# A change to a kernel

A Trainium2 kernel in raw Bass. Each change is traced through the code before it is run; then its result is given, and at the end why.

## The inputs

From the reference program:

~~~python
kernel_name = 'mk_cond_seq_d2_seqx_r8_5b48ae'
~~~

The reference program's inputs, by name, type and shape:

~~~text
x: float32 [32, 128, 128]
cond_1024: float32 [32, 128]
mask_BxSxSx11_ik0: int32 [32, 128, 128, 11]
L0_cond_W_mod: float32 [128, 768]
L0_cond_b_mod: float32 [768]
L0_cond_W_qkv: float32 [128, 3072]
L0_cond_W_out: float32 [1024, 128]
L0_cond_b_out: float32 [128]
L0_cond_W1: float32 [128, 512]
L0_cond_b1: float32 [512]
L0_cond_W2: float32 [512, 128]
L0_cond_b2: float32 [128]
L1_cond_W_self: float32 [128, 256]
L1_cond_b_self: float32 [128]
L1_cond_w_bias: float32 [11]
L1_cond_b_bias: float32 []
L1_cond_Wq: float32 [2, 128, 128]
L1_cond_bq: float32 [2, 128]
L1_cond_Wk: float32 [2, 128, 128]
L1_cond_bk: float32 [2, 128]
L1_cond_Wout: float32 [2, 16, 8, 128]
L1_cond_bout: float32 [2, 128]
~~~

## The kernel

This version passes the check below. Parts that the changes do not touch are left out, as marked.

~~~python
import numpy as np
import concourse.bass as bass
from concourse import mybir
from contextlib import ExitStack
B, T, D = 32, 128, 128
PAIRS = B // 2
HEADS, DH = 16, 64
INNER = HEADS * DH
CHUNKS = INNER // 128
MLP = 512
MCH = MLP // 128
EPS = 1e-5
QSCALE = DH ** -0.5
NG = 20
L = 11
GH, GD = 16, 8
GSCALE = float(GD) ** -0.5
NEG = -9000000000000000.0
COLS = 8
BM = 2 * NG
ROWCH = B * NG // 128
# ... lines 22 to 27 left out
class Kept:
    pass
# ... lines 30 to 32 left out
        self.parts = parts
class Step:
    def __init__(self, half, par):
        self.half, self.par, self.n = half, par, half * 2 + par
def zero_wait(eng, s, value):
    if not isinstance(value, int) or value > 0:
        eng.wait_ge(s, value)
KEPT = 12
def setup_phase(nc, g, a, ctx):
    def sb(name, shape, dt=F32):
        return ctx.enter_context(nc.sbuf_tensor(name, shape, dt))
    def sem(name):
        return ctx.enter_context(nc.semaphore(name))
# ... lines 46 to 102 left out
    def gpsimd(pool):
        pool.memset(g.ident[:], 0.0).then_inc(ident_steps, 1)
        pool.wait_ge(ident_steps, 1)
        pool.affine_select(out=g.ident[:], in_=g.ident[:], compare_op=ALU.not_equal, fill=1.0, base=0,
                           pattern=[[-1, 128]], channel_multiplier=1).then_inc(ident_steps, 1)
        small = [(b2T[:], a["b2T"]), (b_outT[:], a["b_out"].rearrange("(p o) -> p o", o=1))]
        for dst, src in small:
            pool.dma_start(dst, src).then_inc(small_loaded, 16)
# ... lines 111 to 115 left out
    def scalar(act):
        act.wait_ge(cond_loaded, 16)
        act.activation(sigT[:], cT[:], ACT.Exp, scale=-1.0).then_inc(sig_exp, 1)
# ... lines 119 to 132 left out
    def save_columns(dve, part):
        dve.wait_ge(cols_ready, 1)
        dve.wait_ge(b_modT_loaded, 16)
        for n, j in list(enumerate(COL_OF))[part]:
# ... lines 137 to 164 left out
    def multiply_identity(pe, count):
        for n in range(count):
            pe.matmul(g.bank[2][:, 0:128], g.ident[:], g.ident[:], start=True, stop=True)
    def tensor(pe):
        pe.wait_ge(ident_steps, 2)
        multiply_identity(pe, WARM)
        pe.wait_ge(silu_steps, 3)
        pe.wait_ge(wmod_loaded, 16)
        for n, j in enumerate(COL_OF):
            last = pe.matmul(col_ps[:, n, :], w_mod[:, j, :], siluT[:], start=True, stop=True)
        last.then_inc(cols_ready, 1)
# ... lines 176 to 178 left out
    def wait_high(pe, steps):
        pe.wait_ge(hi_ready, steps)
# ... lines 181 to 188 left out
def edge_phase(nc, g, ctx):
    def sem(name):
        return ctx.enter_context(nc.semaphore(name))
    TS = T // PAIRS
    CELLS = BM + ROWCH * TS
    raw = g.early[:, 0:CELLS * L].bitcast(I32).rearrange("p (r l) -> p r l", l=L)
    val = g.early[:, CELLS * L:2 * CELLS * L].rearrange("p (r l) -> p r l", l=L)
    off = g.early[:, 0:PAIRS * BM]
# ... lines 197 to 201 left out
    sums_turned = sem("e_sums_turned")
# ... lines 203 to 206 left out
    LOADS = 1 + ROWCH
    def sums_of(i, which):
        at = bass.ds(i * TS, TS) if not isinstance(i, int) else slice(i * TS, i * TS + TS)
        return g.sums[:, which].rearrange("p (j t) -> p j t", j=CELLS // TS)[:, :, at]
    def load(sp, i):
        toks = bass.ds(i * TS, TS) if not isinstance(i, int) else slice(i * TS, i * TS + TS)
        sp.dma_start(raw[:, 0:BM, :].rearrange("p r l -> p (r l)"),
                     adj_p[i][:, :, 0:NG, :].rearrange("b t m l -> t b (m l)")).then_inc(cells_loaded, 16)
        for c in range(ROWCH):
            dst = raw[:, BM + c * TS:BM + c * TS + TS, :].rearrange("p t l -> p (t l)")
# ... lines 217 to 228 left out
                           ALU.mult).then_inc(cells_weighted, 1)
    def sum_labels(dve, i):
        dve.wait_ge(cells_weighted, i + 1)
# ... lines 232 to 243 stand in the diff
        dve.tensor_scalar(off, g.sums[:, 0, first], 0.0, NEG, ALU.is_le, ALU.mult).then_inc(off_made, 1)
        dve.wait_ge(off_made, 1)
        dve.scalar_tensor_tensor(out=off, in0=g.sums[:, 1, first], scalar=g.b_bias[:], in1=off,
                                 op0=ALU.add, op1=ALU.add).then_inc(off_made, 1)
        dve.wait_ge(off_made, 2)
        dve.tensor_copy(g.sums[:, 0, first].rearrange("p (i j k) -> p i j k", i=PAIRS, k=TS),
                        off.rearrange("p (j i k) -> p i j k", i=PAIRS, k=TS)).then_inc(g.edges_made, 1)
    def make_turned_bias(dve):
        first = slice(0, PAIRS * BM)
        by_row = lambda t, m: t.rearrange("p (r m) -> p r m", m=m)
        from_rows = lambda bank: [(by_row(bank[:, 0:4 * T], MAIN), slice(0, MAIN)),
                                  (by_row(bank[:, 4 * T:5 * T], REST), slice(MAIN, NG))]
        dve.wait_ge(g.edges_made, 1)
        dve.wait_ge(sums_turned, 1)
        for src, at in from_rows(g.bank[0]):
# ... lines 259 to 264 stand in the diff
                                            op1=ALU.add)
        last.then_inc(g.edges_made, 1)
    return Programs(load=load, wait_raw_free=wait_raw_free, cast=cast, sum_cells=sum_cells, weigh=weigh, sum_labels=sum_labels,
                    turn_sums=turn_sums, make_bias=make_bias,
                    make_turned_bias=make_turned_bias)
def attention_phase(nc, g, ctx, setup, ffn, graph, edges):
    def sb(name, shape, dt=F32):
        return ctx.enter_context(nc.sbuf_tensor(name, shape, dt))
    def sem(name):
        return ctx.enter_context(nc.semaphore(name))
    x_in = sb("x_in", [128, 2, D])
    x_res = sb("x_res", [128, 2, D])
    gate_cols = sb("gate_cols", [128, 2, 2])
# ... lines 278 to 296 left out
    s_ps = [g.bank[n][:].rearrange("p (e j k) -> p e j k", e=2, j=4) for n in range(2)]
    t_ps = [g.bank[2][:, 512 * n:512 * n + 512] for n in range(2)]
    proj_ps = [g.bank[3][:, 512 * n:512 * n + 512] for n in range(2)]
    last_pT = [pT, g.wide[:, CHUNKS * 2 * T:CHUNKS * 2 * T + 8 * T].rearrange("p (m t) -> p m t", m=8)]
    last_ps = [t_ps[0], proj_ps[0]]
    TURNED, WEIGHTED = (1, 2, 5, 6), (3, 4, 7, 8)
# ... lines 303 to 313 left out
    gate_cols_ready = sem("gate_cols_ready")
# ... lines 315 to 317 left out
    gated = sem("gated")
# ... lines 319 to 340 left out
    def wait_saved(eng, i, k):
        eng.wait_ge(proj_saved[k % 2], task_count(i, k))
    def wait_bank(eng, i, k):
        zero_wait(eng, proj_saved[k % 2], task_count(i, k) - 1)
    def more(i, k):
        return not isinstance(i, int) or 0 <= i + k < PAIRS
    LAST = PAIRS - 1
    def run_bodies(eng, body, last_body):
        body(0)
        body(1)
        with eng.Fori(2, PAIRS - 2) as i:
            body(i)
        body(PAIRS - 2)
        last_body()
    def load_x(eng, i):
        eng.dma_start(x_in[:], g.x_p[i]).then_inc(x_loaded, 16)
    def load_residual(eng, i):
        eng.dma_start(x_res[:], g.x_p[i]).then_inc(residual_loaded, 16)
    def sync(sp):
        def body(i):
# ... lines 361 to 367 left out
            if more(i, 1):
                edges.parts["wait_raw_free"](sp, i + 1)
                edges.parts["load"](sp, i + 1)
# ... lines 371 to 379 left out
        edges.parts["load"](sp, 0)
# ... lines 381 to 383 left out
        run_bodies(sp, body, last_body)
# ... lines 385 to 427 left out
    def tensor(pe):
        def turn_x(i):
            pe.wait_ge(xhat_ready, i * 2 + 4)
            wait_bank(pe, i, XT)
            for b in range(2):
                last = pe.transpose(proj_ps[0][:, b * T:b * T + T], xhat[:, b, :], g.ident[:])
            last.then_inc(proj_full[0], 1)
        def project_qk(i, k, parts=(None, None)):
            c = (QK0 + QK1).index(k)
            wait_bank(pe, i, k)
            for which in range(2):
                dst = proj_ps[k % 2][:, which * 256:which * 256 + 256]
                cols = slice(which * INNER + c * 128, which * INNER + c * 128 + 128)
                if parts[which] is not None:
                    setup.parts["wait_high"](pe, parts[which] + 1)
                pe.matmul(dst, g.wq_hi[:, cols], xT_hi[:], start=True, stop=False)
                pe.matmul(dst, g.wq_hi[:, cols], xT_lo[:], start=False, stop=False)
                if parts[which] is not None:
                    pe.wait_ge(g.part_split[parts[which]], 1)
# ... lines 447 to 508 left out
        def turn_back(i):
            pe.wait_ge(gated, i)
            for b in range(2):
                last = pe.transpose(proj_ps[1][:, (2 + b) * T:(3 + b) * T], gatedT[:, b, :], g.ident[:])
            last.then_inc(turned_back, 1)
# ... lines 514 to 713 left out
    def vector(dve):
# ... lines 715 to 741 left out
        def row_max(i, unit):
            par = unit % 2
            dve.wait_ge(scores_ready, i * 4 + (unit + 1))
            dve.tensor_reduce(out=neg_max[:, par, :].rearrange("p (e j) -> p e j", e=2), in_=s_ps[par],
                              op=ALU.max, axis=AX.X, negate=True).then_inc(max_ready, 1)
# ... lines 747 to 766 left out
        def gate(i):
            dve.tensor_copy(gate_cols[:], g.modT[:, bass.ds(i * 2 - 2, 2), 6:8]
                            if not isinstance(i, int) else g.modT[:, 2 * i - 2:2 * i, 6:8]
                            ).then_inc(gate_cols_ready, 1)
            dve.wait_ge(gate_cols_ready, i)
# ... lines 772 to 775 left out
            last.then_inc(gated, 1)
        def residual(i):
            dve.wait_ge(residual_loaded, i * 16)
            if not isinstance(i, int) or i > 1:
                dve.wait_ge(x1_stored, (i - 1) * 16)
            dve.wait_ge(turned_back, i)
            flat = lambda t: t[:].rearrange("p b f -> p (b f)")
            dve.tensor_tensor(flat(x1), proj_ps[1][:, 2 * T:4 * T], flat(x_res), ALU.add).then_inc(proj_saved[1], 1)
# ... lines 784 to 822 left out
        def save_last(unit, grp):
            count = LAST * 4 + (unit + 1) if grp else LAST * 8 + TURNED[unit]
            dve.wait_ge(turn_full[grp], count)
# ... lines 826 to 837 left out
        def last_body():
            invert_sums(LAST, 1)
            ffn.parts["moments_first"](dve)
            row_max(LAST, 2)
            save_last(0, 0)
            save_last(0, 1)
            row_max(LAST, 3)
# ... lines 845 to 849 left out
            gate(LAST)
            save_last_oT(0)
            residual(LAST)
# ... lines 853 to 855 left out
            edges.parts["sum_cells"](dve, LAST)
# ... lines 857 to 859 left out
            gate(PAIRS)
            residual(PAIRS)
# ... lines 862 to 864 left out
        def save_first(k, dst):
            dve.wait_ge(proj_full[k % 2], task_count(-1, k))
            dve.tensor_copy(dst, proj_ps[k % 2]).then_inc(proj_saved[k % 2], 1)
        part = setup.parts
        part["make_silu"](dve)
# ... lines 870 to 873 left out
        part["save_columns"](dve, slice(0, 2))
        part["wait_first_columns"](dve)
        modulate(-1)
        part["split"](dve, 0)
        part["save_columns"](dve, slice(2, 6))
        for k in range(2, 4):
            part["split"](dve, k)
        part["save_rows"](dve)
        part["split"](dve, 4)
        ln_moments(1)
        row_max(0, 0)
        dve.wait_ge(ln_stats_made, 6)
        ln_aggregate()
        save_first(V0[0], v[:, 0, 0:512])
        part["split"](dve, 5)
        row_max(0, 1)
        save_first(QK1[2], qk[:, (QK0 + QK1).index(QK1[2])].rearrange("p w b t -> p (w b t)"))
        invert_sums(0, 0)
        ln_apply(1)
        save_first(V0[1], v[:, 1, 0:512])
        part["split_w1"](dve)
        run_bodies(dve, body, last_body)
# ... lines 896 to 900 left out
def step_from(s, k):
    return Step(s.half + (s.par + k) // 2, (s.par + k) % 2)
def more(s, k):
    return not isinstance(s.n, int) or 0 <= s.n + k < PAIRS
def at(s, n):
    return isinstance(s.n, int) and s.n == n
def ffn_phase(nc, g, ctx, graph, edges):
    def sb(name, shape, dt=F32):
        return ctx.enter_context(nc.sbuf_tensor(name, shape, dt))
    def sem(name):
        return ctx.enter_context(nc.semaphore(name))
# ... lines 912 to 923 left out
    gate_cols = sb("f_gate_cols", [128, 2, 2, COLS])
# ... lines 925 to 930 left out
    hid_ps = [g.bank[n][:].rearrange("p (c t) -> p c t", c=MCH) for n in range(2)]
    first_turn_ps, next_turn_ps = g.bank[0][:, 0:2 * T], g.bank[2][:, 0:2 * T]
    back_ps = g.bank[2][:, 512:512 + 2 * D]
    out_ps = [g.bank[3][:, 512 * n:512 * n + 2 * T] for n in range(2)]
    x_loaded, res_loaded = sems("f_x_loaded"), sems("f_res_loaded")
    x2_stored = g.x2_stored
# ... lines 937 to 943 left out
    gate_cols_ready = sem("f_gate_cols_ready")
    turned = sem("f_turned")
    modulated = sem("f_modulated")
    xT_split = sem("f_xT_split")
    hid_full = sem("f_hid_full")
    gelu_done = sem("f_gelu_done")
    out_full = sem("f_out_full")
    gated = sem("f_gated")
# ... lines 952 to 967 stand in the diff
        def load_x(s):
            sp.dma_start(x_in[:, s.par], g.x1_p[s.n]).then_inc(x_loaded[s.par], 16)
        def body(s):
            if more(s, 4):
                sp.wait_ge(xhat_ready, step_from(s, 2).n * 2 + 2)
                if at(step_from(s, 4), PAIRS - 1):
                    sp.wait_ge(g.x1_stored, PAIRS * 16)
                load_x(step_from(s, 4))
        if first:
            sp.wait_ge(g.x1_stored, 2 * 16)
            load_x(Step(0, 0))
            load_x(Step(0, 1))
            return
# ... lines 981 to 987 stand in the diff
        def rstd_of(s):
            pool.wait_ge(meanvar_made, s.n * 2 + 2)
# ... lines 990 to 992 left out
        def store(s):
            pool.wait_ge(x2_ready, s.n + 1)
            pool.dma_start(g.x2_p[s.n], x2[:, s.par]).then_inc(x2_stored[s.par], 16)
        def body(s):
            if more(s, 2) and not at(s, -1):
                rstd_of(step_from(s, 2))
            if more(s, -2):
                store(step_from(s, -2))
                if more(s, 0):
                    if at(s, PAIRS - 1):
                        pool.wait_ge(g.x1_stored, PAIRS * 16)
                    load_res(s)
        if part == "second":
            rstd_of(Step(0, 1))
            return
        if part == "first":
# ... lines 1009 to 1011 left out
            rstd_of(Step(0, 0))
            return
# ... lines 1014 to 1020 stand in the diff
            zero_wait(pe, modulated, s.n)
            for b in range(2):
                last = pe.transpose(turn_ps(s)[:, b * T:b * T + T], xhat[:, b, :], g.ident[:])
            last.then_inc(turned, 1)
        def hidden(s, first):
            if first == 0:
                pe.wait_ge(xT_split, s.n * 2 + 2)
            for c in range(first, first + 2):
                dst, cols = hid_ps[s.par][:, c, :], slice(c * 128, c * 128 + 128)
                pe.matmul(dst, g.w1_hi[:, cols], xT_hi[:], start=True, stop=False)
                pe.matmul(dst, g.w1_hi[:, cols], xT_lo[:], start=False, stop=False)
                last = pe.matmul(dst, g.w1_lo[:, cols], xT_hi[:], start=False, stop=True)
            last.then_inc(hid_full, 1)
        def output(s):
            pe.wait_ge(gelu_done, s.n * 4 + 4)
            zero_wait(pe, gated, s.n - 1)
            for c in range(MCH):
                last = pe.matmul(out_ps[s.par], g.w2[:, c, :], hT[:, s.par, c, :],
                                 start=(c == 0), stop=(c == MCH - 1))
            last.then_inc(out_full, 1)
        def turn_back(s):
            pe.wait_ge(gated, s.n + 1)
            zero_wait(pe, x2_ready, s.n)
            for b in range(2):
                last = pe.transpose(back_ps[:, b * D:b * D + D], gatedT[:, b, :], g.ident[:])
            last.then_inc(turned_back, 1)
        def body(s):
            if more(s, 0):
                hidden(s, 0)
            if more(s, 1):
# ... lines 1051 to 1060 stand in the diff
                output(step_from(s, -1))
# ... lines 1062 to 1074 stand in the diff
    def scalar(act, first=False):
        def gelu(s, first):
            act.wait_ge(hid_full, s.n * 2 + (first // 2 + 1))
            for c in range(first, first + 2):
                act.activation(hT[:, s.par, c, :], hid_ps[s.par][:, c, :], ACT.Gelu,
                               bias=g.b1T[:, c:c + 1]).then_inc(gelu_done, 1)
        def modulate(s):
# ... lines 1082 to 1087 left out
            last.then_inc(modulated, 1)
        def gate(s):
            act.wait_ge(gate_cols_ready, s.n + 1)
            act.wait_ge(out_full, s.n + 1)
            zero_wait(act, turned_back, s.n)
            for b in range(2):
                last = act.activation(gatedT[:, b, :], out_ps[s.par][:, b * T:b * T + T], ACT.Identity,
                                      scale=gate_cols[:, s.par, b, 4:5], bias=gate_cols[:, s.par, b, 5:6])
            last.then_inc(gated, 1)
        def body(s):
            if more(s, 0):
                gelu(s, 0)
            if more(s, 1):
# ... lines 1101 to 1114 stand in the diff
            for b in range(2):
                dve.bn_stats(stats[:, b, :], x_in[:, s.par, b, :]).then_inc(stats_made, 1)
            dve.wait_ge(stats_made, s.n * 2 + 2)
# ... lines 1118 to 1125 left out
        def copy_cols(dst, s, ready):
            at = bass.ds(s.n * 2, 2) if not isinstance(s.n, int) else slice(2 * s.n, 2 * s.n + 2)
            dve.tensor_copy(dst[:, s.par], g.modT[:, at, :]).then_inc(ready, 1)
        def split(s):
            flat = xT[:].rearrange("p b t -> p (b t)")
            dve.wait_ge(modulated, s.n + 1)
# ... lines 1132 to 1135 left out
        def residual(s):
            flat = lambda t: t[:, s.par].rearrange("p b f -> p (b f)")
            dve.wait_ge(res_loaded[s.par], s.half * 16 + 16)
            zero_wait(dve, x2_stored[s.par], s.half * 16)
            dve.wait_ge(turned_back, s.n + 1)
            dve.tensor_tensor(flat(x2), back_ps, flat(x_res), ALU.add).then_inc(x2_ready, 1)
        def sum_rows(s):
            at = bass.ds(s.n * 2, 2) if not isinstance(s.n, int) else slice(2 * s.n, 2 * s.n + 2)
            dve.wait_ge(x2_ready, s.n + 1)
            dve.reduce_sum(g.nonzero[:, at], x2[:, s.par], AX.X).then_inc(g.rows_summed, 1)
        def test_rows(s):
            at = bass.ds(s.n * 2, 2) if not isinstance(s.n, int) else slice(2 * s.n, 2 * s.n + 2)
            dve.wait_ge(g.rows_summed, s.n + 1)
            dve.tensor_scalar(g.nonzero[:, at], g.nonzero[:, at], 0.0, None, ALU.not_equal).then_inc(g.rows_tested, 1)
        def body(s):
            if more(s, 2) and not at(s, -1):
                moments(step_from(s, 2))
            if more(s, 1) and not at(s, 0):
                copy_cols(mod_cols, step_from(s, 1), mod_cols_ready)
            if more(s, -1):
                copy_cols(gate_cols, step_from(s, -1), gate_cols_ready)
            if more(s, -2):
                residual(step_from(s, -2))
            if more(s, 1):
                split(step_from(s, 1))
            if more(s, -2):
                sum_rows(step_from(s, -2))
            if more(s, 2):
                normalise(step_from(s, 2))
            if more(s, -2):
# ... lines 1166 to 1171 stand in the diff
        if part == "normalise":
            normalise(Step(0, 0))
            copy_cols(mod_cols, Step(0, 0), mod_cols_ready)
            moments(Step(0, 1))
            return
        if part == "split":
            split(Step(0, 0))
# ... lines 1179 to 1185 stand in the diff
                    turn_first=lambda pe: tensor(pe, True), modulate_first=lambda act: scalar(act, True),
                    split_first=lambda dve: vector(dve, "split"), moments_first=lambda dve: vector(dve, "moments"),
                    normalise_first=lambda dve: vector(dve, "normalise"),
                    load_gelu=lambda act: load_table(act, ACT.Gelu, tables_loaded))
def graph_phase(nc, g, ctx, edges):
    def sb(name, shape, dt=F32):
        return ctx.enter_context(nc.sbuf_tensor(name, shape, dt))
    def sem(name):
        return ctx.enter_context(nc.semaphore(name))
    def sems(name):
        return [sem(f"{name}{n}") for n in range(2)]
    HC = 128 // NG
    KC = HC * NG
    GCH = -(-GH // HC)
# ... lines 1200 to 1211 left out
    kT = sb("g_kT", [128, 2, 2, NG])
# ... lines 1213 to 1219 left out
    wT = sb("g_wT", [KC, 2, GCH, T])
    r_sum = sb("g_r_sum", [128, 2, 2, GH])
    o = g.late_outputs[:].rearrange("p (s b d f) -> p s b d f", s=2, b=2, d=2)
    o_sum = sb("g_o_sum", [128, 2, D])
# ... lines 1224 to 1232 stand in the diff
    x_loaded, res_loaded, q_row_loaded = sems("g_x_loaded"), sems("g_res_loaded"), sems("g_q_row_loaded")
    y_stored = sems("g_y_stored")
    self_b_ready = sem("g_self_b_ready")
# ... lines 1236 to 1239 left out
    q_full, q_saved = sem("g_q_full"), sem("g_q_saved")
    k_full, k_saved = sem("g_k_full"), sem("g_k_saved")
# ... lines 1242 to 1254 left out
    o_added = sem("g_o_added")
    y_ready = sem("g_y_ready")
    rectified = sem("g_rectified")
# ... lines 1258 to 1274 stand in the diff
    def mask_values(pool):
        pool.memset(v_mask[:], 1.0).then_inc(mask_steps, 1)
        pool.wait_ge(mask_steps, 1)
        steps = 1
        for c in range(GCH):
            heads = min(HC, GH - c * HC)
            part = v_mask[:, c * HC:c * HC + heads, :]
            for base, mult, step_h in ((0, 1, -NG), (NG - 1, -1, NG)):
                pool.affine_select(out=part, in_=part, compare_op=ALU.is_ge, fill=0.0, base=base,
                                   pattern=[[step_h, heads], [0, GD]], channel_multiplier=mult
                                   ).then_inc(mask_steps, 1)
                steps += 1
                pool.wait_ge(mask_steps, steps)
    def set_constants(dve):
        dve.wait_ge(g.kept_loaded, KEPT * 16)
        dve.wait_ge(mask_steps, 1 + 2 * GCH)
# ... lines 1291 to 1297 left out
        dve.tensor_tensor(b_gsum[:], b_gsum[:], g.b_self[:], ALU.add).then_inc(consts_set, 1)
    def sync(sp):
# ... lines 1300 to 1305 left out
        def store(s):
            sp.wait_ge(y_ready, s.n + 1)
            sp.dma_start(g.out_p[s.n], y[:, s.par]).then_inc(y_stored[s.par], 16)
        def body(s):
            if more(s, 4):
                done = step_from(s, 2)
                sp.wait_ge(self_saved, done.n + 1)
                load(step_from(s, 4))
            if more(s, -1):
                store(step_from(s, -1))
                if more(s, 1):
                    load_res(step_from(s, 1))
        for n in range(2):
            sp.wait_ge(g.x2_stored[n], 16)
# ... lines 1320 to 1332 stand in the diff
            pool.tensor_tensor(k_block[:, s.par, b], g.blockmask[:].rearrange("p (h m) -> p h m", h=HALF).unsqueeze(1)
                               .broadcast_to([128, 2, HALF, NG]),
                               kT[:, :, b, :].unsqueeze(2).broadcast_to([128, 2, HALF, NG]),
                               ALU.mult).then_inc(k_block_ready, 1)
# ... lines 1337 to 1348 left out
        def add_output_bias(s):
            zero_wait(pool, o_added, s.n * 2 - 2)
            pool.wait_ge(self_saved, s.n + 1)
            pool.tensor_tensor(self_b[:, s.par], self_nat[:, s.par],
                               b_gsum[:].unsqueeze(1).broadcast_to([128, 2, D]), ALU.add).then_inc(self_b_ready, 1)
        def body(s):
            if more(s, -1):
                sum_outputs(step_from(s, -1))
            if more(s, 1):
                add_output_bias(step_from(s, 1))
            if more(s, -1):
                finish(step_from(s, -1))
# ... lines 1361 to 1373 stand in the diff
        def self_features(s):
            pe.wait_ge(xT_saved, s.n + 1)
            zero_wait(pe, q_saved, s.n)
            for b in range(2):
                last = pe.matmul(turns_ps[:, b * D:b * D + D], xT[:, b * T:b * T + T], g.w_self[:, 0, :],
                                 start=True, stop=True)
            last.then_inc(self_full, 1)
        def turn_self(s):
            pe.wait_ge(self_saved, s.n + 1)
            for b in range(2):
                last = pe.transpose(turns_ps[:, b * T:b * T + T], self_nat[:, s.par, b, :], g.ident[:])
            last.then_inc(selfT_full, 1)
        def keys(s):
# ... lines 1387 to 1397 stand in the diff
                                 selfT[:].rearrange("p b t -> p (b t)"), start=True, stop=True)
            last.then_inc(q_full, 1)
        def values(s, b):
# ... lines 1401 to 1404 left out
        def affinity(s, b):
            if b == 0:
                pe.wait_ge(q_saved, s.n + 1)
# ... lines 1408 to 1415 left out
        def turn_w(s, b):
            pe.wait_ge(exp_done, unit_count(s, b))
            if b == 0 and more(s, 1):
                pe.wait_ge(k_saved, s.n + 2)
            for d in range(2):
                zero_wait(pe, wT_saved[d], unit_count(s, b) - 1)
                flat = w[:, b, d].rearrange("p h m -> p (h m)")
                for c in range(GCH):
                    rows = min(KC, HM - c * KC)
                    last = pe.transpose(wT_ps[d][0:rows, c * T:c * T + T], flat[:, c * KC:c * KC + rows],
                                        g.ident[:])
                last.then_inc(wT_full[d], 1)
        def weights_v(s, b):
            pe.wait_ge(v_saved, unit_count(s, b))
            for d in range(2):
                pe.wait_ge(wT_saved[d], unit_count(s, b))
                for c in range(GCH):
# ... lines 1433 to 1439 left out
        def body(s):
# ... lines 1441 to 1443 left out
            if second and not at(s, -2):
# ... lines 1445 to 1447 left out
            if nxt:
                affinity(step_from(s, 1), 0)
            if here:
                weights_v(s, 0)
            if second and not at(s, -2):
                turn_self(step_from(s, 2))
            if here:
                turn_w(s, 1)
            if more(s, 3):
                turn_x(step_from(s, 3))
            if here:
                values(s, 1)
            if nxt:
                affinity(step_from(s, 1), 1)
            if second:
                keys(step_from(s, 2))
# ... lines 1464 to 1481 stand in the diff
        def save_selfT(s):
            act.wait_ge(selfT_full, s.n + 1)
            zero_wait(act, kv6_ready, s.n)
            act.activation(selfT[:].rearrange("p b t -> p (b t)"), turns_ps[:, 0:2 * T], ACT.Identity,
                           bias=g.b_selfT[:]).then_inc(selfT_saved, 1)
        def copy_keys(s):
            act.wait_ge(selfT_saved, s.n + 1)
            zero_wait(act, v_full, unit_count(step_from(s, -2), 1))
            act.activation(kvT6[:, s.par], selfT[:, :, 0:NG].unsqueeze(2).broadcast_to([128, 2, HC, NG]),
                           ACT.Copy).then_inc(kv6_ready, 1)
        def save_q(s):
            act.wait_ge(q_full, s.n + 1)
            for d in range(2):
                last = act.activation(qT[:, d].rearrange("p b t -> p (b t)"), turns_ps[:, d * 2 * T:d * 2 * T + 2 * T],
                                      ACT.Identity, bias=q_bias[:, d:d + 1], scale=GSCALE)
            last.then_inc(q_saved, 1)
        def save_k(s):
# ... lines 1499 to 1505 stand in the diff
            act.wait_ge(o_added, s.n * 2 + 2)
            act.activation(o_sum[:], o_sum[:], ACT.Relu).then_inc(rectified, 1)
        def weights(s, b):
            act.wait_ge(shifted, unit_count(s, b))
            flat = w[:, b].rearrange("p d h m -> p (d h m)")
            act.activation(flat, flat, ACT.Exp).then_inc(exp_done, 1)
        def save_wT(s, b):
            for d in range(2):
                act.wait_ge(wT_full[d], unit_count(s, b))
                full_rows = HM // KC
                act.activation(wT[:, d, 0:full_rows, :].rearrange("p c t -> p (c t)"),
                               wT_ps[d][0:KC, 0:full_rows * T], ACT.Copy)
                rest = HM - full_rows * KC
                act.activation(wT[0:rest, d, full_rows, :], wT_ps[d][0:rest, full_rows * T:GCH * T],
                               ACT.Copy).then_inc(wT_saved[d], 1)
        def body(s):
            here, nxt, second = more(s, 0), more(s, 1), more(s, 2)
            if here:
                save_wT(s, 0)
                weights(s, 1)
            if more(s, -1):
                rectify(step_from(s, -1))
            if second and not at(s, -2):
                save_selfT(step_from(s, 2))
            if here:
                save_wT(s, 1)
            if more(s, 3):
                save_xT(step_from(s, 3))
            if nxt:
                weights(step_from(s, 1), 0)
            if second:
# ... lines 1537 to 1550 stand in the diff
        def save_self(s):
            dve.wait_ge(g.rows_tested, s.n + 1)
            dve.wait_ge(q_row_loaded[s.par], s.half * 16 + 16)
            zero_wait(dve, self_b_ready, s.n - 1)
            dve.wait_ge(self_full, s.n + 1)
            for b in range(2):
                last = dve.scalar_tensor_tensor(out=self_nat[:, s.par, b, :], in0=q_row[:, s.par, b, :],
                                                scalar=nonzero_row(s, b), in1=turns_ps[:, b * D:b * D + D],
# ... lines 1559 to 1564 left out
        def add_bias(s, b):
            dve.wait_ge(aff_full, unit_count(s, b))
            for half in range(2):
                last = dve.tensor_tensor(aff_ps[b][:, half], aff_ps[b][:, half],
                                         g.sums[:, :, bias_at(s, b)].unsqueeze(2)
                                         .broadcast_to([128, 2, HALF, NG]), ALU.add)
            last.then_inc(biased, 1)
        by_head = lambda t: t.rearrange("p (s h) -> p s h", s=2)
        by_half = lambda t: t.rearrange("p s d h m -> p s (d h) m")
        def row_max(s, b):
            dve.wait_ge(biased, unit_count(s, b))
            dve.reduce_max(by_head(w_max[:, b]), by_half(aff_ps[b]), AX.X).then_inc(max_ready, 1)
        def shift_scores(s, b):
            dve.wait_ge(max_ready, unit_count(s, b))
            dve.tensor_tensor(w[:, b].rearrange("p d (s h) m -> p s d (h m)", s=2),
                              aff_ps[b].rearrange("p s d h m -> p s d (h m)"),
                              w_max[:, b].unsqueeze(2).broadcast_to([128, 2 * GH, NG]),
                              ALU.subtract).then_inc(shifted, 1)
# ... lines 1583 to 1590 left out
        def body(s):
            here, nxt, second = more(s, 0), more(s, 1), more(s, 2)
            if here:
                add_bias(s, 1)
                row_max(s, 1)
# ... lines 1596 to 1598 left out
            if here:
                save_v(s, 0)
                shift_scores(s, 1)
            if second and not at(s, -2):
                save_self(step_from(s, 2))
# ... lines 1604 to 1606 left out
            if nxt:
                add_bias(step_from(s, 1), 0)
                row_max(step_from(s, 1), 0)
            if here:
# ... lines 1611 to 1628 stand in the diff
            return ctx.enter_context(nc.sbuf_tensor(name, shape, dt))
        g = Kept()
        g.rows_d = nc.dram_tensor("rows_scratch", (B, D), F32, kind="Internal").ap()
# ... lines 1632 to 1638 left out
        g.ident = sb("ident", [128, 128])
# ... lines 1640 to 1659 left out
        g.gqk_w = sb("gqk_w", [128, 4, D])
# ... lines 1661 to 1671 left out
        g.x2_stored = [ctx.enter_context(nc.semaphore(f"x2_stored{n}")) for n in range(2)]
        g.early = sb("early", [128, 3 * INNER])
        g.sums = sb("edge_sums", [128, 2, PAIRS * BM + ROWCH * T])
        g.edges_made = ctx.enter_context(nc.semaphore("edges_made"))
        g.wide = sb("wide", [128, CHUNKS * 2 * 2 * T])
        g.bank = [ctx.enter_context(nc.psum_tensor(f"banks{n}", [128, 1024], F32)) for n in range(4)]
        setup = setup_phase(nc, g, a, ctx)
        edges = edge_phase(nc, g, ctx)
        graph = graph_phase(nc, g, ctx, edges)
        ffn = ffn_phase(nc, g, ctx, graph, edges)
        attention = attention_phase(nc, g, ctx, setup, ffn, graph, edges)
        with nc.Block() as block:
            @block.sync
            def _(sp):
                attention.sync(sp)
                ffn.sync(sp, attention.parts["store_last_x1"])
                graph.sync(sp)
            @block.gpsimd
            def _(pool):
                attention.gpsimd(pool)
                ffn.gpsimd(pool)
                graph.gpsimd(pool)
            @block.tensor
            def _(pe):
                attention.tensor(pe)
                ffn.tensor(pe)
                graph.tensor(pe)
            @block.scalar
            def _(act):
                attention.scalar(act)
                ffn.scalar(act)
                graph.scalar(act)
            @block.vector
            def _(dve):
                attention.vector(dve)
                ffn.vector(dve)
                graph.vector(dve)
# ... lines 1709 to 1741 left out
~~~

## The check

Each version is built for the chip and then run in the instruction-level simulator with its race detector on. The run must end, and the outputs must be finite and agree with the reference within bounds. A version can fail by a data race, a semaphore race, a deadlock, NaN or inf, wrong values, a read of memory that it has not written, or a refusal by the build. The simulator fills memory that was never written with NaN and refuses most reads of bytes that still belong to an earlier tile. The race detector takes semaphore waits and drains, with what follows from them, as order. Queue order serves between TensorE's matmuls and transposes, except in the row-tile case below; on another engine it does not order a compute instruction's write after an earlier compute instruction's read, whatever the distance. It also counts as data races, when nothing orders them, two engines on one PSUM bank and 32-partition quadrant, reads included; two matmuls from different row tiles of one tiling mode into one bank and quadrant; and two Pool instructions in which different Q7 cores both read or both write the same 16 partitions, the cores being counted from each operand's start partition. A wait on an engine's compute instruction covers its earlier compute instructions. Most reads of SBUF or PSUM bytes last written under another tensor's name are refused, padding included.

## Change 1, to the kernel above

~~~diff
--- before.py
+++ after.py
@@ -232,12 +232,11 @@
         dve.reduce_sum(sums_of(i, 1), val.rearrange("p (j k) l -> p j k l", k=TS), AX.X).then_inc(labels_summed, 1)
     def wait_raw_free(sp, i):
         sp.wait_ge(cells_cast, i)
-    def turn_sums(pe):
+    def turn_sums(pe, which):
         pe.wait_ge(labels_summed, PAIRS)
-        for which in range(2):
-            for c in range(ROWCH):
-                last = pe.transpose(g.bank[which][:, c * T:c * T + T],
-                                    g.sums[:, which, PAIRS * BM + c * T:PAIRS * BM + c * T + T], g.ident[:])
+        for c in range(ROWCH):
+            last = pe.transpose(g.bank[which][:, c * T:c * T + T],
+                                g.sums[:, which, PAIRS * BM + c * T:PAIRS * BM + c * T + T], g.ident[:])
         last.then_inc(sums_turned, 1)
     def make_bias(dve):
         first = slice(0, PAIRS * BM)
@@ -259,6 +258,7 @@
             last = dve.tensor_scalar(by_row(off, NG)[:, :, at], src, 0.0, NEG, ALU.is_le, ALU.mult)
         last.then_inc(off_made, 1)
         dve.wait_ge(off_made, 3)
+        dve.wait_ge(sums_turned, 2)
         for src, at in from_rows(g.bank[1]):
             last = dve.scalar_tensor_tensor(out=by_row(g.sums[:, 1, first], NG)[:, :, at], in0=src,
                                             scalar=g.b_bias[:], in1=by_row(off, NG)[:, :, at], op0=ALU.add,
@@ -952,16 +952,15 @@
     turned_back = sem("f_turned_back")
     x2_ready = sem("f_x2_ready")
     tables_loaded = sem("f_tables_loaded")
-    def run_bodies(eng, body, start_graph, start=0):
+    def run_bodies(eng, body, start=0, stop=PAIRS + 2):
         for n in range(start, 4):
             body(Step(n // 2, n % 2))
         with eng.Fori(2, PAIRS // 2 - 3) as r:
             body(Step(r, 0))
             body(Step(r, 1))
-        for n in range(PAIRS - 6, PAIRS + 2):
-            if n == PAIRS + 1 and start_graph:
-                start_graph(eng)
+        for n in range(PAIRS - 6, stop):
             body(Step(n // 2, n % 2))
+    pair = lambda n: Step(n // 2, n % 2)
     def turn_ps(s):
         return first_turn_ps if at(s, 0) else next_turn_ps
     def sync(sp, store_last_x1=None, first=False):
@@ -981,7 +980,7 @@
         sp.wait_ge(g.x1_stored, (PAIRS - 1) * 16)
         body(Step(-1, 0))
         store_last_x1(sp)
-        run_bodies(sp, body, None, start=-1)
+        run_bodies(sp, body, start=-1)
     def gpsimd(pool, part=None):
         def load_res(s):
             pool.dma_start(x_res[:, s.par], g.x1_p[s.n]).then_inc(res_loaded[s.par], 16)
@@ -1014,7 +1013,15 @@
         pool.wait_ge(g.x1_stored, (PAIRS - 1) * 16)
         load_res(Step(0, 0))
         load_res(Step(0, 1))
-        run_bodies(pool, body, None)
+        run_bodies(pool, body, stop=PAIRS)
+        begin = graph.parts["pool_steps"](pool)
+        begin.block_keys(pair(0), 0)
+        begin.block_keys(pair(0), 1)
+        begin.add_output_bias(pair(0))
+        store(pair(PAIRS - 2))
+        store(pair(PAIRS - 1))
+        begin.block_keys(pair(1), 0)
+        begin.block_keys(pair(1), 1)
     def tensor(pe, first=False):
         def turn(s):
             pe.wait_ge(xhat_ready, s.n * 2 + 2)
@@ -1051,10 +1058,6 @@
                 turn(step_from(s, 1))
             if more(s, 0):
                 hidden(s, 2)
-            if at(s, PAIRS):
-                output(step_from(s, -1))
-                turn_back(step_from(s, -2))
-                return
             if more(s, -2):
                 turn_back(step_from(s, -2))
             if more(s, -1):
@@ -1062,13 +1065,36 @@
         if first:
             turn(Step(0, 0))
             return
-        def start_graph(pe):
-            pe.wait_ge(gated, PAIRS - 1)
-            graph.parts["turn_first"](pe)
-            pe.wait_ge(gelu_done, PAIRS * 4)
-            edges.parts["turn_sums"](pe)
-            graph.parts["features_first"](pe)
-        run_bodies(pe, body, start_graph)
+        run_bodies(pe, body, stop=PAIRS - 1)
+        begin = graph.parts["tensor_steps"](pe)
+        pe.wait_ge(modulated, PAIRS)
+        begin.turn_x(pair(0))
+        hidden(pair(PAIRS - 1), 0)
+        begin.self_features(pair(0))
+        hidden(pair(PAIRS - 1), 2)
+        turn_back(pair(PAIRS - 3))
+        begin.turn_self(pair(0))
+        pe.wait_ge(gelu_done, (PAIRS - 1) * 4)
+        edges.parts["turn_sums"](pe, 0)
+        pe.wait_ge(gelu_done, PAIRS * 4)
+        edges.parts["turn_sums"](pe, 1)
+        pe.wait_ge(x2_ready, PAIRS - 2)
+        begin.keys(pair(0))
+        begin.queries(pair(0))
+        output(pair(PAIRS - 2))
+        begin.turn_x(pair(1))
+        pe.wait_ge(g.edges_made, 2)
+        begin.affinity(pair(0), 0)
+        begin.self_features(pair(1))
+        output(pair(PAIRS - 1))
+        begin.wait_keys(1)
+        turn_back(pair(PAIRS - 2))
+        begin.turn_self(pair(1))
+        begin.turn_x(pair(2))
+        turn_back(pair(PAIRS - 1))
+        begin.affinity(pair(0), 1)
+        begin.keys(pair(1))
+        begin.queries(pair(1))
     def load_table(act, func, inc):
         act.wait_ge(g.kept_loaded, KEPT * 16)
         act.activation(table_seen[:], g.b1T[:, 0:1], func).then_inc(inc, 1)
@@ -1101,14 +1127,32 @@
                 modulate(step_from(s, 1))
             if more(s, 0):
                 gelu(s, 2)
-            if at(s, PAIRS - 1):
-                load_table(act, ACT.Exp, tables_loaded)
+            if at(s, PAIRS - 2):
+                begin.save_xT(pair(0))
             if more(s, -1):
                 gate(step_from(s, -1))
         if first:
             modulate(Step(0, 0))
             return
-        run_bodies(act, body, graph.parts["save_first"])
+        begin = graph.parts["scalar_steps"](act)
+        run_bodies(act, body, stop=PAIRS - 1)
+        gelu(pair(PAIRS - 1), 0)
+        gelu(pair(PAIRS - 1), 2)
+        begin.save_selfT(pair(0))
+        begin.save_k(pair(0))
+        begin.wait_constants()
+        begin.save_q(pair(0))
+        begin.copy_keys(pair(0))
+        gate(pair(PAIRS - 2))
+        begin.save_xT(pair(1))
+        load_table(act, ACT.Exp, tables_loaded)
+        gate(pair(PAIRS - 1))
+        begin.save_selfT(pair(1))
+        begin.weights(pair(0), 0)
+        begin.save_xT(pair(2))
+        begin.save_k(pair(1))
+        begin.save_q(pair(1))
+        begin.copy_keys(pair(1))
     def vector(dve, part=None):
         def moments(s):
             dve.wait_ge(x_loaded[s.par], s.half * 16 + 16)
@@ -1166,6 +1210,8 @@
                 test_rows(step_from(s, -2))
             if at(s, 1):
                 edges.parts["sum_labels"](dve, PAIRS - 1)
+            if at(s, PAIRS - 6):
+                edges.parts["make_bias"](dve)
         if part == "moments":
             moments(Step(0, 0))
             return
@@ -1179,7 +1225,26 @@
             normalise(Step(0, 1))
             copy_cols(mod_cols, Step(0, 1), mod_cols_ready)
             return
-        run_bodies(dve, body, graph.parts["self_first"])
+        run_bodies(dve, body, stop=PAIRS - 1)
+        begin = graph.parts["vector_steps"](dve)
+        copy_cols(gate_cols, pair(PAIRS - 2), gate_cols_ready)
+        begin.save_self(pair(0))
+        residual(pair(PAIRS - 3))
+        sum_rows(pair(PAIRS - 3))
+        test_rows(pair(PAIRS - 3))
+        copy_cols(gate_cols, pair(PAIRS - 1), gate_cols_ready)
+        edges.parts["make_turned_bias"](dve)
+        dve.wait_ge(g.edges_made, 2)
+        begin.add_bias(pair(0), 0)
+        begin.save_self(pair(1))
+        begin.row_max(pair(0), 0)
+        begin.shift_scores(pair(0), 0)
+        residual(pair(PAIRS - 2))
+        sum_rows(pair(PAIRS - 2))
+        test_rows(pair(PAIRS - 2))
+        residual(pair(PAIRS - 1))
+        sum_rows(pair(PAIRS - 1))
+        test_rows(pair(PAIRS - 1))
     return Programs(sync=sync, gpsimd=gpsimd, tensor=tensor, scalar=scalar, vector=vector,
                     rstd_first=lambda pool: gpsimd(pool, "first"), rstd_second=lambda pool: gpsimd(pool, "second"),
                     load_first=lambda sp: sync(sp, first=True),
@@ -1224,9 +1289,9 @@
     y = sb("g_y", [128, 2, 2, D])
     aff_ps = [g.bank[n][:].rearrange("p (s c) -> p s c", s=2)[:, :, 0:HM]
               .rearrange("p s (d h m) -> p s d h m", d=2, h=GH // 2) for n in range(2)]
-    wT_ps = [g.bank[2][:, 512 * n:512 * n + GCH * T] for n in range(2)]
-    k_ps = g.bank[2][:, GCH * T:GCH * T + 2 * BM]
-    turns_ps = g.bank[3][:, 0:512]
+    wT_ps = [g.bank[3][:, 0:GCH * T], g.bank[2][:, 512:512 + GCH * T]]
+    first_k_ps, next_k_ps = g.bank[2][:, 768:768 + 2 * BM], g.bank[3][:, GCH * T:GCH * T + 2 * BM]
+    turns_ps = g.bank[2][:, 0:512]
     vo_ps = g.bank[3][:, 512:1024]
     v_ps = vo_ps[0:KC, 0:2 * GH * GD].rearrange("p (d h v) -> p d h v", d=2, h=GH)
     out_ps = vo_ps[:, 0:2 * GH * GW].rearrange("p (d h v) -> p d h v", d=2, h=GH)
@@ -1258,17 +1323,17 @@
     consts_set = sem("g_consts_set")
     mask_steps = sem("g_mask_steps")
     def run_bodies(eng, body):
-        for n in range(-1, 4):
+        for n in range(4):
             body(Step(n // 2, n % 2))
         with eng.Fori(2, PAIRS // 2 - 2) as r:
             body(Step(r, 0))
             body(Step(r, 1))
         for n in range(PAIRS - 4, PAIRS + 1):
             body(Step(n // 2, n % 2))
+    def k_ps(s):
+        return first_k_ps if at(s, 0) else next_k_ps
     def unit_count(s, b):
         return s.n * 2 + (b + 1)
-    zero = Step(0, 0)
-    first_step = Step(-1, 0)
     def bias_at(s, b):
         at = s.n * BM + b * NG
         return slice(at, at + NG) if isinstance(s.n, int) else bass.ds(at, NG)
@@ -1320,13 +1385,16 @@
             load(Step(0, n))
         for n in range(2):
             load_res(Step(0, n))
+        sp.wait_ge(g.x2_stored[0], 2 * 16)
+        body(Step(-1, 0))
+        sp.wait_ge(g.x2_stored[1], 2 * 16)
+        body(Step(-1, 1))
         for n in range(2):
             sp.wait_ge(g.x2_stored[n], PAIRS // 2 * 16)
-        body(first_step)
         run_bodies(sp, body)
         for n in range(2):
             sp.wait_ge(y_stored[n], PAIRS // 2 * 16)
-    def gpsimd(pool):
+    def gpsimd(pool, steps=False):
         def block_keys(s, b):
             if b == 0:
                 pool.wait_ge(k_saved, s.n + 1)
@@ -1361,13 +1429,18 @@
             if more(s, 2):
                 block_keys(step_from(s, 2), 0)
                 block_keys(step_from(s, 2), 1)
-        pool.wait_ge(consts_set, 1)
-        body(first_step)
+        if steps:
+            pool.wait_ge(consts_set, 1)
+            begin = Kept()
+            begin.block_keys, begin.add_output_bias = block_keys, add_output_bias
+            return begin
         run_bodies(pool, body)
-    def tensor(pe, part=None):
+    def tensor(pe, steps=False):
         def turn_x(s):
             pe.wait_ge(x_loaded[s.par], s.half * 16 + 16)
             zero_wait(pe, selfT_saved, s.n)
+            if at(s, 1):
+                pe.wait_ge(q_saved, 1)
             for b in range(2):
                 last = pe.transpose(turns_ps[:, b * T:b * T + T], x_in[:, s.par, b, :], g.ident[:])
             last.then_inc(xT_full, 1)
@@ -1387,11 +1460,11 @@
             pe.wait_ge(selfT_saved, s.n + 1)
             zero_wait(pe, wT_saved[0], unit_count(step_from(s, -2), 1))
             for d in range(2):
-                last = pe.matmul(k_ps[:, d * BM:d * BM + BM], g.gqk_w[:, 2 + d, :],
+                last = pe.matmul(k_ps(s)[:, d * BM:d * BM + BM], g.gqk_w[:, 2 + d, :],
                                  selfT[:, :, 0:NG], start=True, stop=True)
             last.then_inc(k_full, 1)
         def queries(s):
-            if more(s, 1):
+            if more(s, 1) and not at(s, 0):
                 pe.wait_ge(xT_saved, s.n + 2)
             for d in range(2):
                 last = pe.matmul(turns_ps[:, d * 2 * T:d * 2 * T + 2 * T], g.gqk_w[:, d, :],
@@ -1464,18 +1537,14 @@
                 queries(step_from(s, 2))
             if here:
                 weights_v(s, 1)
-        if part == "turn":
-            turn_x(zero)
-            return
-        if part == "features":
-            self_features(zero)
-            return
-        turn_self(zero)
-        pe.wait_ge(consts_set, 1)
-        body(first_step)
-        pe.wait_ge(g.edges_made, 2)
+        if steps:
+            begin = Kept()
+            begin.turn_x, begin.self_features, begin.turn_self = turn_x, self_features, turn_self
+            begin.keys, begin.queries, begin.affinity = keys, queries, affinity
+            begin.wait_keys = lambda count: pe.wait_ge(k_saved, count)
+            return begin
         run_bodies(pe, body)
-    def scalar(act, first=False):
+    def scalar(act, steps=False):
         def save_xT(s):
             act.wait_ge(xT_full, s.n + 1)
             act.activation(xT[:], turns_ps[:, 0:2 * T], ACT.Copy).then_inc(xT_saved, 1)
@@ -1499,7 +1568,7 @@
             zero_wait(act, k_block_ready, s.n * 2)
             act.wait_ge(k_full, s.n + 1)
             for d in range(2):
-                last = act.activation(kT[:, d].rearrange("p b m -> p (b m)"), k_ps[:, d * BM:d * BM + BM],
+                last = act.activation(kT[:, d].rearrange("p b m -> p (b m)"), k_ps(s)[:, d * BM:d * BM + BM],
                                       ACT.Identity, bias=g.gqk_b[:, 2 + d:3 + d])
             last.then_inc(k_saved, 1)
         def rectify(s):
@@ -1537,14 +1606,14 @@
                 save_k(step_from(s, 2))
                 save_q(step_from(s, 2))
                 copy_keys(step_from(s, 2))
-        if first:
-            save_xT(zero)
-            return
-        save_selfT(zero)
-        act.wait_ge(consts_set, 1)
-        body(first_step)
+        if steps:
+            begin = Kept()
+            begin.save_xT, begin.save_selfT, begin.copy_keys = save_xT, save_selfT, copy_keys
+            begin.save_k, begin.save_q, begin.weights = save_k, save_q, weights
+            begin.wait_constants = lambda: act.wait_ge(consts_set, 1)
+            return begin
         run_bodies(act, body)
-    def vector(dve, first=False):
+    def vector(dve, steps=False):
         def nonzero_row(s, b):
             at = s.n * 2 + b
             return g.nonzero[:, at:at + 1] if isinstance(at, int) else g.nonzero[:, bass.ds(at, 1)]
@@ -1611,18 +1680,16 @@
                 save_v(s, 1)
             if nxt:
                 shift_scores(step_from(s, 1), 0)
-        if first:
-            edges.parts["make_bias"](dve)
-            save_self(zero)
-            edges.parts["make_turned_bias"](dve)
-            return
-        dve.wait_ge(g.edges_made, 2)
-        body(first_step)
+        if steps:
+            begin = Kept()
+            begin.save_self, begin.add_bias, begin.row_max = save_self, add_bias, row_max
+            begin.shift_scores = shift_scores
+            return begin
         run_bodies(dve, body)
     return Programs(sync=sync, gpsimd=gpsimd, tensor=tensor, scalar=scalar, vector=vector, mask_values=mask_values,
                     set_constants=set_constants,
-                    turn_first=lambda pe: tensor(pe, "turn"), features_first=lambda pe: tensor(pe, "features"),
-                    save_first=lambda act: scalar(act, True), self_first=lambda dve: vector(dve, True))
+                    pool_steps=lambda pool: gpsimd(pool, True), tensor_steps=lambda pe: tensor(pe, True),
+                    scalar_steps=lambda act: scalar(act, True), vector_steps=lambda dve: vector(dve, True))
 def build(nc, a):
     with ExitStack() as ctx:
         def sb(name, shape, dt=F32):
~~~

### Trace

1. The diff, hunk by hunk.
 - `turn_sums` takes `which` and turns one half; `sums_turned` now reaches 2. `make_turned_bias` adds a wait for 2 before reading `g.bank[1]`.
 - The ffn `run_bodies` loses `start_graph` and gains `stop`. PE, ACT and DVE stop after body 14, Pool after body 15. Each then runs a hand-written tail mixing ffn steps with graph steps.
 - `make_bias` moves to DVE body 10 (`PAIRS - 6`).
 - PSUM: each `g.bank[n]` is two 2 KiB banks. `turns_ps` becomes bank 4, `wT_ps` banks 6 and 5, `first_k_ps` bank 5 (columns 768:848), `next_k_ps` bank 6 (384:464).
 - Graph `run_bodies` starts at 0. Sync runs bodies -2 and -1 by hand. PE loses its `consts_set` wait; `turn_x` gains `q_saved` at pair 1.

2. Geometry: HC = 6, KC = 120, GCH = 3, so `wT_ps[1]` is `g.bank[2][:, 512:896]`. The ffn `back_ps` is `g.bank[2][:, 512:768]`, in the same bank 5. `out_ps` is in banks 6 and 7; `hid_ps` fills banks 0-1 and 2-3.

3. Loops. Ffn: 0..3, the Fori covers 4..9, then 10..14. Body 10 has an integer step, so `make_bias` runs once. Does it read `sums` before the DVE has finished it? `sum_labels` for pair 15 ran in body 1, and `moments` waits on the DVE's own later `stats_made`, which covers earlier DVE work. `off` is the start of `g.early`, as `raw` is; another alias of that memory is in lines left out.

4. `sums_turned`: `turn_sums(pe, 0)` follows `gelu_done` 60, so the gelus of pair 14 have finished reading banks 0-1. `turn_sums(pe, 1)` follows 64, freeing banks 2-3. The DVE reads bank[0] after 1 and bank[1] after 2. PE writes affinity there only after `g.edges_made` 2. These conflicts are closed.

5. The removed PE `consts_set` wait: does `g.gqk_w` reach `keys` unloaded? `load_table` on ACT waits `kept_loaded`, but its first call site is left out. In the printed tail Pool waits `consts_set` and ACT has `begin.wait_constants()` only before `save_q`. `keys(0)` can rest on the earlier ACT table load (`load_gelu`) being followed through `selfT_saved`. The printed lines show no fault here, though the call itself is unseen.

6. Bank 4. `pe.wait_ge(modulated, PAIRS)` closes the last ffn turn. `turn_x(0)` is read by `save_xT(0)`; `self_features(0)` waits `xT_saved` 1; `turn_self(0)` waits `self_saved` 1; `keys(0)` waits `selfT_saved` 1, which also frees the bank for `queries(0)`. `turn_x(1)` has the new `q_saved` 1. Pair 1 repeats this, and `queries(1)` waits `xT_saved` 3. Every change of user has a wait.

7. Bank 5 up to the tail's end. `pe.wait_ge(x2_ready, PAIRS - 2)` lets `residual(13)` finish before `keys(0)`. `begin.wait_keys(1)` lets ACT finish `save_k(0)` before `turn_back(14)`. `turn_back(15)` waits `x2_ready` 15, hence `residual(14)`. Banks 6 and 7: `turn_back(14)` waits `gated` 15 before `keys(1)` writes bank 6; `turn_back(15)` waits `gated` 16 before anything writes bank 7.

8. Deadlock by hand. ACT's `gate(14)` needs `out_full` 15, which PE issues after `queries(0)`, which needs `save_selfT(0)`, earlier on ACT. ACT's `gate(15)` needs `turned_back` 15; PE reaches it after `xT_saved` 2, earlier on ACT. DVE's `residual(14)` needs the same turn-back. Pool's `block_keys(0)` needs `k_saved` 1 and gives `k_block_ready` 2, which `save_k(1)` needs. Pool stores 14 and 15 follow `x2_ready` 15 and 16. Sync waits for 32 on each `x2_stored`, then loads pairs 2 and 3 after `self_saved` 1 and 2; `turn_x(2)` has its data. No cycle appears.

9. Step coverage: old graph bodies -2 and -1 did, among other steps, keys/queries 0 and 1, `turn_x` 1 and 2, both affinities of pair 0, and `weights(0,0)`. All are in the tails.

10. The first graph body on PE. `turn_w(0,0)` must lie in the left-out lines before `affinity(step_from(s, 1), 0)`, since `weights_v(s, 0)` follows and waits `wT_saved`. With d = 1 it writes bank 5, columns 512:896, over `back_ps` of pair 15. Question: has `residual(15)` finished reading `back_ps`? That needs `x2_ready` 16 or something that follows from it.

11. The waits of `turn_w(0,0)`: `exp_done` 1, `k_saved` 2, `wT_saved` 0 (no wait). `exp_done` 1 comes from `weights(0,0)`, after `shifted` 1. The DVE tail issues `begin.shift_scores(pair(0), 0)` before `residual(pair(PAIRS - 2))` and `residual(pair(PAIRS - 1))`, so it says nothing of them. In the old order the DVE's `add_bias(0,0)` came after `residual(15)`, so `shifted` did cover it.

12. `k_saved` 2 is ACT's `save_k(1)`, which waits `k_block_ready` 2 and `k_full` 2. Pool gives 2 before `store(pair(PAIRS - 2))`, so it carries no `x2_ready` 16. Between `turn_back(15)` and `turn_w`, PE also waits `selfT_saved` 2 and `xT_saved` 3, both from ACT, independent of `residual(15)`. If it comes before `turn_w`, `self_features(2)` adds `q_saved` 2, also ACT. The block keys of pair 1 follow `store(15)` on Pool and would carry 16, but they are needed by `affinity(1,0)`, after `turn_w(0,0)`. Waits inside `affinity(0,1)` and `values` are partly left out; the pair-0 keys they need precede the stores.

13. So PE's write of bank 5 and the DVE's read in `residual(15)` have no printed order. The Trainium skill's PSUM page states that two engines on one bank and quadrant collide, and asks for a semaphore per bank and quadrant. The data would probably arrive in time, but the detector judges order.

14. Forecast: the tail orders every reuse except the last one of `back_ps`. The earliest expected failure is a data race on bank 5 between `turn_w(0,0)` and `residual(15)`. The remaining doubt is an unseen wait before `turn_w`.

Verdict before the run: it fails with a data race (chance of passing: 17 in 100).

### Result

The version failed with a data race.

~~~text
PsumBankConflict: PSUM bank conflict (core 0): PE WRITE(banks2) and the earlier DVE READ(banks2) both use PSUM bank 5, partitions 0-31, and nothing orders them: the earlier instruction is DVE instruction #860 and engine PE is only synchronized with DVE instructions through #857.
Prior Instruction I-5355 : DVE TensorTensor wait:S[f_turned_back]>=16 out=[dt.float32@f_x2_set+256:[[512, 128], [1, 256]]] in=[dt.float32@banks2_set+512:[[1024, 128], [1, 256]], dt.float32@f_x_res_set+256:[[512, 128], [1, 256]]] op=AluOpType.add  update:S[f_x2_ready]++1
Current Instruction I-2657 :  PE Matmult out=[dt.float32@banks2_set+512:[[1024, 120], [1, 128]]] in=[dt.float32@ident_set:[[128, 128], [1, 128]], dt.float32@late_weights_set+320:[[1280, 128], [1, 120]]] start_tensor_calc=True stop_tensor_calc=True is_transpose=True tile_size=(128, 128) tile_position=(0, 0) 
~~~

## Trying a fix

Step 13 found it: bank 5 is `banks2` from column 512. DVE #860, waiting for `f_turned_back` 16, is `residual(15)`; PE, synchronized only through #857, writes `turn_w(0,0)`'s transpose with `d = 1`. PE needs `x2_ready` 16 before graph bodies, once its tail is issued.

~~~diff
--- before.py
+++ after.py
@@ -1096,4 +1096,5 @@
         begin.keys(pair(1))
         begin.queries(pair(1))
+        pe.wait_ge(x2_ready, PAIRS)
     def load_table(act, func, inc):
         act.wait_ge(g.kept_loaded, KEPT * 16)
~~~

`x2_ready` reaches 16 when `residual(15)` finishes, so every later PE write of bank 5 follows that read. The new wait stands after `turn_back(15)` and both early self-feature steps, so DVE's inputs are already issued and no cycle appears. The count is the final one, leaving no later increment to race. Unseen aliases of `late_weights` or a fault in the first graph bodies could still surface, but the printed bank reuses agree. Chance of passing: 84 in 100.

The patched version passed the check.

The pass confirms that waiting for `x2_ready` 16 closes the race, and that no unseen alias or fault in the first graph bodies fails the check; the patched version was not run on a chip. The patch cures the fault. It orders more than the fault needs: all graph-body work on PE waits for `residual(15)`, though only bank 5 needs it. A wait in `turn_w` before the first pair's `d = 1` transposes would be narrower.

## Why change 1 failed

The deciding rule comes from the check: two engines on one PSUM bank and quadrant need an order, reads included. The Trainium skill's PSUM page says that hardware does not arbitrate such a collision and that it gives wrong data. A chip is therefore exposed too; whether the two overlap in time was not run. The write also covers columns that `back_ps` holds, so if it lands before `residual(15)` has read them, that step adds wrong values.

Before the change, `add_bias(0,0)` and the scores followed `residual(15)` on the DVE, so `exp_done` 1 covered it. The change issues `begin.shift_scores(pair(0), 0)` before `residual(pair(PAIRS - 1))`, so `exp_done` 1 no longer covers that read.

The trace in hindsight. The forecast was right. Steps 10 to 12 decided it and hold: they name the bank, both instructions and the reason `exp_done` does not cover `residual(15)`.

Step 10 rested on left-out lines for the place of `turn_w(0,0)` in the graph body. Step 12 did so for the waits in `affinity` and `values` and for the place of `self_features(2)`. The result settles that doubt: no unseen wait covered `residual(15)`. Step 5's table-load call is also unseen, but the patched version keeps that order and passes. Step 13's "The data would probably arrive in time" was a guess about timing that no run tests. The trace named no second fault, and the run of the patched version showed none.

To carry over. When the start of one phase is interleaved into the tail of another, list for each PSUM bank that both use the last access that another engine makes in the old phase, and check that the new user's waits cover it, by its own count or by something that follows from it. A consumer chain that covered it only by its former place in the queue no longer does once it is moved ahead of that access.
